# A change to a kernel

A Trainium2 kernel in raw Bass. Each change is traced through the code before it is run; then its result is given, and at the end why.

## The inputs

From the reference program:

~~~python
kernel_name = 'mk_decoder_postln_d1_seqx_r8_6ca796'
~~~

The reference program's inputs, by name, type and shape:

~~~text
x: float32 [32, 128, 128]
ctx_1024: float32 [32, 128, 128]
mask_BxS2_bf0: bool [32, 128]
L0_attn_wq: float32 [128, 128]
L0_attn_wk: float32 [128, 128]
L0_attn_wv: float32 [128, 128]
L0_attn_wo: float32 [128, 128]
L0_xattn_Wq: float32 [128, 128]
L0_xattn_bq: float32 [128]
L0_xattn_Wk: float32 [128, 128]
L0_xattn_bk: float32 [128]
L0_xattn_Wv: float32 [128, 128]
L0_xattn_bv: float32 [128]
L0_ffn_Wr: float32 [8, 128]
L0_ffn_br: float32 [8]
L0_ffn_W1: float32 [8, 512, 128]
L0_ffn_b1: float32 [8, 512]
L0_ffn_W2: float32 [8, 128, 512]
L0_ffn_b2: float32 [8, 128]
L0_ffn_gamma: float32 [128]
L0_ffn_beta: float32 [128]
~~~

## The kernel

This version passes the check below. Parts that the changes do not touch are left out, as marked.

~~~python
from contextlib import ExitStack
import concourse.bass as bass
from concourse import mybir
def decoder_layer(nc, x, ctx_1024, mask, wq, wk, wv, wo, Wq, bq, Wk, bk, Wv, bv,
                  Wr, br, W1, b1, W2, b2, gamma, beta, out):
    F32, BF16, F16 = mybir.dt.float32, mybir.dt.bfloat16, mybir.dt.float16
    U8, U32, I32 = mybir.dt.uint8, mybir.dt.uint32, mybir.dt.int32
    ALU, ACT, AX = mybir.AluOpType, mybir.ActivationFunctionType, mybir.AxisListType
    B, P, D = x.shape
    H, HD = 16, D // 16
    E, F = W1.shape[0], W1.shape[1]
    FC = F // P
    TB = 4
    T = B // TB
    NT = TB * P
    HS = 32
    HG = D // HS
    X_SCALE = 8.0
    NEG = -1e30
    ROUND = 1.5 * 2.0 ** 23
    A_STEPS, B_STEPS, C_STEPS = 86, 64, 96
    CREDIT = 16
    ctx = ExitStack()
    with ctx:
        def sb(name, shape, dt=F32):
            return ctx.enter_context(nc.sbuf_tensor(name, shape, dt))
        counters = []
        def sem(name):
            s = ctx.enter_context(nc.semaphore(name))
            counters.append(s)
            return s
        def after(eng, s, n):
            eng.wait_ge(s, n + CREDIT)
        def after_dma(eng, s, n):
            eng.wait_ge(s, 16 * (n + CREDIT))
        class Chain:
            def __init__(self, eng, s):
                self.eng, self.s, self.n, self.turn = eng, s, 0, 0
            def __call__(self, instruction):
                instruction.then_inc(self.s, 1)
                self.n += 1
            def settle(self):
                self.eng.wait_ge(self.s, self.n + self.turn)
        X = sb("X", [P, B, D])
        Y = sb("Y", [P, B, D])
# ... lines 46 to 53 left out
        W_T = sb("W_T", [P, 3, D])
        b_qkv = sb("b_qkv", [P, 3, D])
# ... lines 56 to 74 left out
        ident = sb("ident", [P, P])
        ident16 = sb("ident16", [P, P], BF16)
        ones = sb("ones", [P, P])
        sel = sb("sel", [3 * E, E, P], BF16)
        diag = sb("diag", [3 * E, 3, E])
        half = sb("half", [P, B])
        mask8 = sb("mask8", [B, P], U8)
        mask_f = sb("mask_f", [B, P])
        mask_neg = sb("mask_neg", [P, B])
# ... lines 84 to 86 left out
        PS = ctx.enter_context(nc.psum_tensor("PS", [P, 8, 512], F32))
        x_in = ctx.enter_context(nc.semaphore("x_in"))
        w_in = ctx.enter_context(nc.semaphore("w_in"))
        xw_in = ctx.enter_context(nc.semaphore("xw_in"))
        ffn_in = ctx.enter_context(nc.semaphore("ffn_in"))
        out_done = ctx.enter_context(nc.semaphore("out_done"))
        consts = ctx.enter_context(nc.semaphore("consts"))
        prep_pe = ctx.enter_context(nc.semaphore("prep_pe"))
        prep_dve = ctx.enter_context(nc.semaphore("prep_dve"))
        prep_act = ctx.enter_context(nc.semaphore("prep_act"))
        prep_pool = ctx.enter_context(nc.semaphore("prep_pool"))
        w_abs_ready = ctx.enter_context(nc.semaphore("w_abs_ready"))
        w_split = ctx.enter_context(nc.semaphore("w_split"))
        b1_psum = ctx.enter_context(nc.semaphore("b1_psum"))
        dve_chain = ctx.enter_context(nc.semaphore("dve_chain"))
        act_chain = ctx.enter_context(nc.semaphore("act_chain"))
        pool_chain = ctx.enter_context(nc.semaphore("pool_chain"))
# ... lines 104 to 139 left out
        yq_f = sb("yq_f", [P, TB, D])
# ... lines 141 to 149 left out
        shuffle = nc.dram_tensor("shuffle", [B, H, P, HD], F32, kind="Internal").ap()
# ... lines 151 to 174 left out
        cs = sb("cs", [P, TB, D])
        x1T = sb("x1T", [P, TB, P])
        cT = sb("cT", [P, TB, P])
        Qa = sb("Qa", [P, 4, H, HS])
        Ka = sb("Ka", [P, 4, H, HS])
        Va = sb("Va", [P, 8, H, HD + 1])
        QT = sb("QT", [P, 2, HG, P])
        KT = sb("KT", [P, 4, HG, P])
        QmT = sb("QmT", [P, 2, HG, P])
        m2 = sb("m2", [P, 4, H])
        PT = W1_raw[:].rearrange("p (a h) q -> p a h q", a=2)
        sum2 = sb("sum2", [P, H])
        rsum2 = sb("rsum2", [P, H])
        att2 = sb("att2", [P, TB, D])
        z2 = sb("z2", [P, TB, D])
        bn2 = sb("bn2", [P, TB, 6])
        mv2 = sb("mv2", [P, TB, 2])
        ve2 = sb("ve2", [P, TB])
        rstd2 = sb("rstd2", [P, TB])
# ... lines 194 to 197 left out
        x1T_ready = sem("x1T_ready")
        cT_ready = sem("cT_ready")
        proj_psum = sem("proj_psum")
        qkva_ready = sem("qkva_ready")
        qT_psum = sem("qT_psum")
        kT_psum = sem("kT_psum")
        qT_ready = sem("qT_ready")
        kT_ready = sem("kT_ready")
        score_psum = sem("score_psum")
        max_done = sem("max_done")
        m_ready = sem("m_ready")
        qmT_psum = sem("qmT_psum")
        qmT_ready = sem("qmT_ready")
        scoreT_psum = sem("scoreT_psum")
        p_ready = sem("p_ready")
        pv_psum = sem("pv_psum")
        att_ready = sem("att_ready")
        ve2_ready = sem("ve2_ready")
        rstd2_ready = sem("rstd2_ready")
# ... lines 217 to 270 left out
        stored = sem("stored")
        def bc(ap, n):
            return ap.unsqueeze(2).broadcast_to((ap.shape[0], ap.shape[1], n))
        def batch(t, i):
            return bass.ds(TB * t + i, 1)
        def tile(t):
            return bass.ds(TB * t, TB)
        def turns(eng, lag, body, chain=None, steps=0):
            for u in range(lag):
                body(u, u % 2, lambda l, u=u: 0 <= u - l < T)
            with eng.Fori(0, (T - lag) // 2) as pair:
                if chain:
                    first = chain.n
                    chain.turn = pair * steps
                for v in range(2):
                    body(2 * pair + (lag + v), (lag + v) % 2, lambda l: True)
            if chain:
                made = chain.n - first
                assert made == steps, f"the loop makes {made} steps"
                chain.turn = 0
                chain.n += made * ((T - lag) // 2 - 1)
            for u in range(T, T + lag):
                body(u, u % 2, lambda l, u=u: 0 <= u - l < T)
        NC = E * FC
        def prepared(g):
            return (1, g + 2) if g + 2 < E else (0, g + 2 - E)
        block = ctx.enter_context(nc.Block())
        def bcast_dma(eng, dst, src, s):
            eng.dma_start(dst, src.rearrange("(a n) -> a n", a=1).broadcast_to((P, src.shape[0]))).then_inc(s, 16)
        @block.sync
        def _(sp):
# ... lines 302 to 322 left out
            bcast_dma(sp, bet[:], beta, ffn_in)
            def a_turn(u, parity, there):
                for j in range(TB):
                    l, i = divmod(j - 2, TB)
# ... lines 327 to 345 left out
        def _(pool):
# ... lines 347 to 349 left out
            ch(pool.memset(sel[:], 1.0))
            pool.memset(ones[:], 1.0).then_inc(consts, 1)
            pool.memset(half[:], -0.5).then_inc(consts, 1)
            ch.settle()
            for m in (ident, ident16):
                pool.affine_select(out=m[:], in_=m[:], compare_op=ALU.not_equal, fill=1.0, base=0,
                                   pattern=[[-1, P]], channel_multiplier=1).then_inc(consts, 1)
            pool.iota(eiota[:], pattern=[[0, TB], [1, E]], base=0, channel_multiplier=0,
                      allow_small_or_imprecise_dtypes=True).then_inc(consts, 1)
            ch(pool.memset(diag[:], 0.0))
            ch.settle()
# ... lines 361 to 366 left out
            ch(pool.tensor_tensor(diag[:, 0, :], diag[:, 0, :], diag[:, 2, :], ALU.add))
            ch.settle()
            pool.tensor_tensor(sel[:], bc(diag[:, 0, :], P), sel[:], ALU.mult).then_inc(consts, 1)
            ch(pool.memset(Qa[:], 0.0))
            ch(pool.memset(Ka[:], 0.0))
            ch.settle()
            pool.memset(Qa[:, :, :, HD + 1], 1.0).then_inc(consts, 1)
            pool.memset(Ka[:, :, :, HD], 1.0).then_inc(consts, 1)
            pool.memset(Va[:, :, :, HD], 1.0).then_inc(consts, 1)
            pool.memset(xa[:, :, D - 1], 1.0).then_inc(consts, 1)
            pool.wait_ge(prep_dve, 3)
            pool.tensor_tensor(rms1[:], ssq1[:], half[:], ALU.pow).then_inc(prep_pool, 1)
            pool.wait_ge(w_abs_ready, 1)
            pool.partition_all_reduce(w_top_abs[:], w_top_abs[:], P, bass.bass_isa.ReduceOp.max).then_inc(prep_pool, 1)
            def a_turn(u, parity, there):
                for j in range(TB):
                    k = TB * u + j
# ... lines 384 to 401 left out
                    if j == 3 and there(1):
                        after(pool, ms2_ready, u)
                        pool.tensor_tensor(rms2[:], ms2[:], half[:, 0:TB], ALU.pow).then_inc(rms2_ready, 1)
                    if j == 2 and there(2):
                        after(pool, ve1_ready, u - 1)
                        pool.tensor_tensor(rstd1[:], ve1[:], half[:, 0:TB], ALU.pow).then_inc(rstd1_ready, 1)
            turns(pool, 2, a_turn)
            def b_turn(u, parity, there):
                if there(0):
                    after(pool, x1_ready, u + 1)
                    after(pool, x1T_psum, u)
                    pool.tensor_copy(x1s[:], X[:, tile(u), :]).then_inc(x1s_ready, 1)
                if there(2):
                    after(pool, ve2_ready, u - 1)
                    pool.tensor_tensor(rstd2[:], ve2[:], half[:, 0:TB], ALU.pow).then_inc(rstd2_ready, 1)
            turns(pool, 2, b_turn)
            def c_turn(u, parity, there):
                for n in range(NC):
                    if n % FC == 2:
                        split_tile, e = prepared(n // FC)
                        if there(split_tile):
                            i = E * (u - split_tile) + e
                            after(pool, xe_ready, i + 1)
                            after(pool, h_psum, FC * (i - 3))
                            pool.tensor_tensor(spare_pool[:], half[:, 0:1], half[:, 0:1], ALU.mult)
                            pch(pool.tensor_scalar(x_hi[:, e % 4, :], xe[:, e % 2, :], 1.0, None, ALU.mult))
                            pch.settle()
                            pool.tensor_tensor(x_lo[:, e % 4, :], xe[:, e % 2, :], x_hi[:, e % 4, :],
                                               ALU.subtract).then_inc(xsplit_ready, 1)
                    if n == 7 and there(2):
                        after(pool, ve3_ready, u - 1)
                        pool.tensor_tensor(rstd3[:], ve3[:], half[:, 0:TB], ALU.pow).then_inc(rstd3_ready, 1)
                    if n == 15 and there(2):
                        after(pool, ve4_ready, u - 1)
                        pool.tensor_tensor(rstd4[:], ve4[:], half[:, 0:TB], ALU.pow).then_inc(rstd4_ready, 1)
            pch = ch
            turns(pool, 2, c_turn, ch, 2 * E)
        @block.tensor
        def _(pe):
            pe.wait_ge(consts, 10)
            pe.wait_ge(prep_dve, 1)
            pe.matmul(PS[:, 0, 0:4], ones[:], w_abs[:], start=True, stop=True).then_inc(prep_pe, 1)
            pe.transpose(PS[:, 1, 0:B], mask_f[:], ident[0:B, 0:B]).then_inc(prep_pe, 1)
            pe.wait_ge(prep_dve, 4)
            for n in range(4):
# ... lines 447 to 452 left out
            pe.wait_ge(ffn_in, 16 * 10)
            pe.transpose(PS[:, 7, 0:E * FC], b1_rows[:], ident[0:E * FC, 0:E * FC]).then_inc(b1_psum, 1)
            pe.wait_ge(prep_dve, 7)
            for g in range(E * FC // 4):
# ... lines 457 to 461 left out
                last.then_inc(prep_pe, 1)
            pe.transpose(PS[:, 6, 0:E], Wr_raw[:], ident[0:E, 0:E]).then_inc(prep_pe, 1)
            pe.wait_ge(prep_act, 12)
            pe.wait_ge(w_split, E)
            def a_turn(u, parity, there):
                if there(0):
                    after(pe, xq_ready, u + 1)
# ... lines 469 to 473 left out
                def project(j):
                    if there(0):
                        after(pe, qkv_ready, TB * u + j - 1)
                        pe.matmul(PS[:, 1 + j % 2, 0:3 * D], xqT[:, j, :],
                                  w_intT[:, 0:3, :].rearrange("p a d -> p (a d)"),
                                  start=True, stop=True).then_inc(qkv_psum, 1)
                project(0)
                project(1)
# ... lines 482 to 498 left out
            def b_turn(u, parity, there):
                if there(0):
                    after(pe, x1s_ready, u + 1)
                    after(pe, qmT_ready, TB * u - 3)
                    for i in range(TB):
                        last = pe.transpose(PS[:, 4, i * P:(i + 1) * P], x1s[:, i, :], ident[:])
                    last.then_inc(x1T_psum, 1)
                    after_dma(pe, ctx_in, u + 1)
                    after(pe, kT_ready, TB * u - 1)
                    for i in range(TB):
                        last = pe.transpose(PS[:, 5, i * P:(i + 1) * P], cs[:, i, :], ident[:])
                    last.then_inc(cT_psum, 1)
                for j in range(TB):
                    k = TB * u + j
                    l, i = divmod(j - 2, TB)
                    if there(-l):
                        after(pe, qT_ready, k - 1)
                        after(pe, kT_ready, k - 1)
                        for a in range(2):
                            after(pe, p_ready, 2 * (k - 5) + a + 1)
                            after(pe, max_done, 2 * (k - 3) + a + 1)
                            for g in range(HG):
                                for h in (2 * a, 2 * a + 1):
                                    rows = slice(HS * h, HS * h + HS)
                                    last = pe.matmul(PS[:, h, g * P:(g + 1) * P], QT[rows, i % 2, g, :],
                                                     KT[rows, i, g, :], start=True, stop=True)
                            last.then_inc(score_psum, 1)
                    if there(0):
                        if j == 0:
                            after(pe, x1T_ready, u + 1)
                            after(pe, cT_ready, u + 1)
                        after(pe, qkva_ready, k)
                        pe.matmul(PS[:, 6, 0:D], x1T[:, j, :], W_T[:, 0, :], start=True, stop=True)
                        pe.matmul(PS[:, 6, D:3 * D], cT[:, j, :], W_T[:, 1:3, :].rearrange("p a d -> p (a d)"),
                                  start=True, stop=True).then_inc(proj_psum, 1)
                    l, i = divmod(j - 1, TB)
                    if there(-l):
                        after(pe, qkva_ready, k)
                        after(pe, qmT_ready, k - 3)
                        after(pe, kT_ready, k - 1)
                        for g in range(HG):
                            last = pe.transpose(PS[:, 4, g * P:(g + 1) * P],
                                                Qa[:, i, g * HG:(g + 1) * HG, :].rearrange("p h r -> p (h r)"), ident[:])
                        last.then_inc(qT_psum, 1)
                        for g in range(HG):
                            last = pe.transpose(PS[:, 5, g * P:(g + 1) * P],
                                                Ka[:, i, g * HG:(g + 1) * HG, :].rearrange("p h r -> p (h r)"), ident[:])
                        last.then_inc(kT_psum, 1)
                    l, i = divmod(j - 3, TB)
                    if there(-l):
                        after(pe, m_ready, k - 2)
                        after(pe, qT_ready, k if there(-((j - 1) // TB)) else B)
                        after(pe, qmT_ready, k - 3)
                        for g in range(HG):
                            last = pe.transpose(PS[:, 4, g * P:(g + 1) * P],
                                                Qa[:, i, g * HG:(g + 1) * HG, :].rearrange("p h r -> p (h r)"), ident[:])
                        last.then_inc(qmT_psum, 1)
                    l, i = divmod(j - 4, TB)
                    if there(-l):
                        after(pe, qmT_ready, k - 3)
                        for a in range(2):
                            after(pe, max_done, 2 * (k - 2) + a + 1 if there(-((j - 2) // TB)) else 2 * B)
                            after(pe, p_ready, 2 * (k - 5) + a + 1)
                            for g in range(HG):
                                for h in (2 * a, 2 * a + 1):
                                    rows = slice(HS * h, HS * h + HS)
                                    last = pe.matmul(PS[:, h, g * P:(g + 1) * P], KT[rows, i, g, :],
                                                     QmT[rows, i % 2, g, :], start=True, stop=True)
                            last.then_inc(scoreT_psum, 1)
                    l, i = divmod(j - 5, TB)
                    if there(-l):
                        after(pe, p_ready, 2 * (k - 4))
                        after(pe, att_ready, k - 5)
                        for h in range(H):
                            last = pe.matmul(PS[:, 7, h * (HD + 1):(h + 1) * (HD + 1)], PT[:, i % 2, h, :],
                                             Va[:, (TB * parity + j - 5) % 8, h, :], start=True, stop=True)
                        last.then_inc(pv_psum, 1)
            turns(pe, 2, b_turn)
            after(pe, att_ready, B)
            def c_turn(u, parity, there):
                def down(n, lag):
                    i = NC * (u - lag) + n
                    after(pe, h_lo_ready, i + 1)
                    o = PS[:, 4 + (parity - lag) % 2, :]
                    pe.matmul(o, W2_hi[:, n, :], h_hi[:, n % 4, :], start=False, stop=False)
                    pe.matmul(o, W2_hi[:, n, :], h_lo[:, n % 4, :], start=False, stop=False)
                    pe.matmul(o, W2_lo[:, n, :], h_hi[:, n % 4, :], start=False,
                              stop=(n == NC - 1)).then_inc(down_done, 1)
                for n in range(NC):
# ... lines 588 to 592 left out
                    if there(1):
# ... lines 594 to 600 left out
                        pe.matmul(PS[:, n % 4, :], W1_lo[:, n, :], x_hi[:, e % 4, :], start=False,
                                  stop=True).then_inc(h_psum, 1)
                    if n < 2:
                        if there(2):
# ... lines 605 to 643 left out
        def _(act):
# ... lines 645 to 656 left out
            act.wait_ge(prep_pe, 13)
            act.copy(Wr_T[:], PS[:, 6, 0:E]).then_inc(prep_act, 1)
            act.wait_ge(prep_dve, 6)
            def a_turn(u, parity, there):
                if there(0):
                    after(act, xqT_psum, u + 1)
                    after(act, qkv_psum, TB * u)
                    act.copy(xqT[:].rearrange("p a d -> p (a d)"), PS[:, 0, 0:256].bitcast(BF16)).then_inc(xqT_ready, 1)
                for j in range(TB):
                    if there(0):
                        k = TB * u + j
                        after(act, qkv_psum, k + 1)
                        after(act, av_prod, k - 1)
                        act.copy(qkv[:, j % 2, :], PS[:, 1 + j % 2, 0:3 * D]).then_inc(qkv_ready, 1)
                    l, i = divmod(j - 1, TB)
                    l = -l
                    if there(l):
# ... lines 674 to 676 left out
                        act.activation(E1[:, i % 2, :], S1d[:, i % 2, :], ACT.Exp,
                                       scale=c_qk[:, batch(u - l, i)]).then_inc(e1_ready, 1)
                    if j == 3 and there(1):
                        after_dma(act, y_in, TB * u)
                        after(act, ms2_ready, u - 1)
                        act.activation(ysq[:], Y[:, tile(u - 1), :], ACT.Square).then_inc(ysq_ready, 1)
                    if j == 1 and there(2):
                        after(act, yqT_psum, u - 1)
                        after(act, wo_psum, u - 2)
                        act.copy(yqT[:].rearrange("p a d -> p (a d)"), PS[:, 3, 0:256].bitcast(BF16)).then_inc(yqT_ready, 1)
            turns(act, 2, a_turn)
            def b_turn(u, parity, there):
                if there(0):
                    after(act, x1T_psum, u + 1)
                    after(act, proj_psum, TB * u)
                    act.copy(x1T[:].rearrange("p a d -> p (a d)"), PS[:, 4, :]).then_inc(x1T_ready, 1)
                    after(act, cT_psum, u + 1)
                    act.copy(cT[:].rearrange("p a d -> p (a d)"), PS[:, 5, :]).then_inc(cT_ready, 1)
                for j in range(TB):
                    k = TB * u + j
                    l, i = divmod(j - 1, TB)
                    if there(-l):
                        after(act, qT_psum, k)
                        after(act, score_psum, 2 * (k - 2))
                        act.copy(QT[:, i % 2, :, :].rearrange("p a d -> p (a d)"), PS[:, 4, :]).then_inc(qT_ready, 1)
                        after(act, kT_psum, k)
                        after(act, scoreT_psum, 2 * (k - 4))
                        act.copy(KT[:, i, :, :].rearrange("p a d -> p (a d)"), PS[:, 5, :]).then_inc(kT_ready, 1)
                    l, i = divmod(j - 3, TB)
                    if there(-l):
                        after(act, qmT_psum, k - 2)
                        act.copy(QmT[:, i % 2, :, :].rearrange("p a d -> p (a d)"), PS[:, 4, :]).then_inc(qmT_ready, 1)
                    l, i = divmod(j - 4, TB)
                    if there(-l):
                        after(act, pv_psum, k - 5)
                        for a in range(2):
                            after(act, scoreT_psum, 2 * (k - 4) + a + 1)
                            act.activation(PT[:, i % 2].rearrange("p (g h) q -> p h g q", g=HG)[:, 2 * a:2 * a + 2],
                                           PS[:, 2 * a:2 * a + 2, :].rearrange("p h (g q) -> p h g q", g=HG),
                                           ACT.Exp, scale=HD ** -0.5).then_inc(p_ready, 1)
            turns(act, 2, b_turn)
            def c_turn(u, parity, there):
                for n in range(NC):
                    if there(1):
                        i = NC * (u - 1) + n
                        after(act, h_psum, i + 1)
                        after(act, down_done, i - 3)
                        act.activation(h_hi[:, n % 4, :], PS[:, n % 4, :], ACT.Relu).then_inc(h_hi_ready, 1)
                    if n == 2 and there(2):
                        after(act, down_done, NC * (u - 1))
                        after(act, y3_psum, u - 2)
                        act.activation(oT, PS[:, 4 + parity, :], ACT.Copy, scale=o_scale[:]).then_inc(oT_ready, 1)
                    if n == 9 and there(0):
                        after(act, xaT_psum, u + 1)
                        after(act, xe_ready, E * (u - 1))
                        act.activation(xaT[:, parity, :], PS[:, 7, :], ACT.Copy, scale=X_SCALE).then_inc(xaT_ready, 1)
                    if n == 17 and there(0):
                        after(act, gap_ready, u + 1)
                        act.activation(eg[:], gap[:], ACT.Exp, scale=1 / X_SCALE).then_inc(eg_ready, 1)
                    if n == 23 and there(0):
                        after(act, rwT_psum, u + 1)
                        act.copy(rwT[:, parity, :], PS[0:3 * E, 7, 0:256].bitcast(BF16)).then_inc(rwT_ready, 1)
            turns(act, 2, c_turn)
        @block.vector
        def _(dve):
            ch = Chain(dve, dve_chain)
            step, settle = ch, ch.settle
            def settle_apart():
                settle()
                dve.memset(spare[:], 0.0)
            dve.wait_ge(w_in, 16 * 5)
            step(dve.tensor_copy(mask_f[:], mask8[:]))
            settle()
            dve.tensor_reduce(w_abs[:], w_raw[:], AX.X, ALU.add, apply_absolute_value=True).then_inc(prep_dve, 1)
            dve.wait_ge(x_in, 64)
            dve.tensor_reduce(amax1[:], X[:], AX.X, ALU.max, apply_absolute_value=True).then_inc(prep_dve, 1)
            dve.wait_ge(prep_act, 1)
            step(dve.tensor_reduce(ssq1[:], sq_all[:], AX.X, ALU.add))
            settle()
            dve.tensor_scalar(ssq1[:], ssq1[:], 1.0 / D, 1e-6, ALU.mult, ALU.add).then_inc(prep_dve, 1)
            dve.wait_ge(prep_pe, 2)
            step(dve.tensor_scalar(w_mean[:], PS[:, 0, 0:4], 1.0 / (D * D), 1e-5, ALU.mult, ALU.max))
# ... lines 759 to 829 left out
            def norm_stats(z, bn, mv, ve, ready):
                for i in range(TB):
                    step(dve.bn_stats(bn[:, i, :], z[:, i, :]))
                settle_apart()
                for i in range(TB):
                    step(dve.bn_aggr(mv[:, i, :], bn[:, i, :]))
                settle()
                dve.tensor_scalar(ve[:], mv[:, :, 1], 1e-5, None, ALU.add).then_inc(ready, 1)
            def norm_apply(o, z, mv, rstd):
                for i in range(TB):
                    last = dve.tensor_scalar(o(i), z[:, i, :], mv[:, i, 0:1], rstd[:, i:i + 1], ALU.subtract, ALU.mult)
                    if i < TB - 1:
                        step(last)
                return last
            def a_turn(u, parity, there):
# ... lines 845 to 851 left out
                for j in range(TB):
# ... lines 853 to 882 left out
                    if j == 3 and there(1):
# ... lines 884 to 887 left out
                        settle()
                        dve.tensor_scalar(ms2[:], ssq2[:], 1.0 / D, 1e-6, ALU.mult, ALU.add).then_inc(ms2_ready, 1)
                    if j == 0 and there(2):
                        after(dve, rms2_ready, u - 1)
# ... lines 892 to 903 left out
                        settle()
                        dve.tensor_scalar(yq[:], yq_g[:], ROUND, -ROUND, ALU.add, ALU.add).then_inc(yq_ready, 1)
                    if j == 2 and there(2):
                        after(dve, wo_psum, u - 1)
# ... lines 908 to 913 left out
                    if j == 3 and there(2):
                        after(dve, rstd1_ready, u - 1)
                        norm_apply(lambda i: X[:, batch(u - 2, i), :], z1, mv1, rstd1).then_inc(x1_ready, 1)
            turns(dve, 2, a_turn, ch, A_STEPS)
            def b_turn(u, parity, there):
                for j in range(TB):
                    k = TB * u + j
                    l, i = divmod(j - 2, TB)
                    if there(-l):
                        for a in range(2):
                            after(dve, score_psum, 2 * (k - 2) + a + 1)
                            dve.tensor_reduce(m2[:, i, :].rearrange("p (g h) -> p h g", g=HG)[:, 2 * a:2 * a + 2],
                                              PS[:, 2 * a:2 * a + 2, :].rearrange("p h (g t) -> p h g t", g=HG),
                                              AX.X, ALU.max).then_inc(max_done, 1)
                        after(dve, max_done, 2 * (k - 1))
                        dve.tensor_scalar(Qa[:, i, :, HD], m2[:, i, :], -1.0, -0.1 * NEG, ALU.mult,
                                          ALU.min).then_inc(m_ready, 1)
                    if there(0):
                        after(dve, proj_psum, k + 1)
                        after(dve, qmT_psum, k - 3)
                        after(dve, pv_psum, k - 7)
                        p = PS[:, 6, 0:3 * D].rearrange("p (a h d) -> p a h d", a=3, h=H)
                        bb = b_qkv[:].rearrange("p a (h d) -> p a h d", h=H)
                        step(dve.tensor_tensor(Qa[:, j, :, 0:HD], p[:, 0], bb[:, 0], ALU.add))
                        step(dve.tensor_tensor(Va[:, TB * parity + j, :, 0:HD], p[:, 2], bb[:, 2], ALU.add))
                        step(dve.tensor_scalar(Ka[:, j, :, HD + 1], ones[:, 0:H], mask_neg[:, batch(u, j)], None, ALU.mult))
                        dve.tensor_tensor(Ka[:, j, :, 0:HD], p[:, 1], bb[:, 1], ALU.add).then_inc(qkva_ready, 1)
                    l, i = divmod(j - 6, TB)
                    if there(-l):
                        after(dve, pv_psum, k - 5)
                        o = PS[:, 7, 0:H * (HD + 1)].rearrange("p (h d) -> p h d", h=H)
                        step(dve.tensor_scalar(sum2[:], o[:, :, HD], 1e-30, None, ALU.max))
                        settle()
                        step(dve.reciprocal(rsum2[:], sum2[:]))
                        settle()
                        dve.tensor_tensor(att2[:, i, :].rearrange("p (h d) -> p h d", h=H), o[:, :, 0:HD],
                                          bc(rsum2[:], HD), ALU.mult).then_inc(att_ready, 1)
                    if j == 1 and there(2):
                        after(dve, att_ready, TB * (u - 1))
                        step(dve.tensor_tensor(z2[:], att2[:], X[:, tile(u - 2), :], ALU.add))
                        settle()
                        norm_stats(z2, bn2, mv2, ve2, ve2_ready)
                    if j == 3 and there(2):
                        after(dve, rstd2_ready, u - 1)
                        norm_apply(lambda i: X[:, batch(u - 2, i), :], z2, mv2, rstd2).then_inc(x2_ready, 1)
            turns(dve, 2, b_turn, ch, B_STEPS)
            after(dve, x2_ready, T)
            gb = gam[:].unsqueeze(1).broadcast_to((P, TB, D))
            be = bet[:].unsqueeze(1).broadcast_to((P, TB, D))
            def c_turn(u, parity, there):
                for n in range(NC):
                    if there(1):
                        after(dve, h_hi_ready, NC * (u - 1) + n + 1)
                        dve.scalar_tensor_tensor(h_lo[:, n % 4, :], PS[:, n % 4, :], 0.0, h_hi[:, n % 4, :],
                                                 ALU.max, ALU.subtract).then_inc(h_lo_ready, 1)
                    if n % FC == 1:
                        lag, e = prepared(n // FC)
# ... lines 971 to 1044 left out
_INS = ["x", "ctx_1024", "mask_BxS2_bf0", "L0_attn_wq", "L0_attn_wk", "L0_attn_wv", "L0_attn_wo",
        "L0_xattn_Wq", "L0_xattn_bq", "L0_xattn_Wk", "L0_xattn_bk", "L0_xattn_Wv", "L0_xattn_bv",
        "L0_ffn_Wr", "L0_ffn_br", "L0_ffn_W1", "L0_ffn_b1", "L0_ffn_W2", "L0_ffn_b2", "L0_ffn_gamma", "L0_ffn_beta"]
def kernel(**inputs):
# ... lines 1049 to 1054 left out
    for name in _INS:
        a = _np.ascontiguousarray(inputs[name])
        arrays[f"in_{name}_dram"] = a
        args.append(nc.dram_tensor(f"in_{name}_dram", a.shape, _mybir.dt.from_np(a.dtype), kind="ExternalInput").ap())
    args.append(nc.dram_tensor("out_dram", inputs["x"].shape, _mybir.dt.float32, kind="ExternalOutput").ap())
# ... lines 1060 to 1063 left out
~~~

## The check

Each version is built for the chip and then run in the instruction-level simulator with its race detector on. The run must end, and the outputs must be finite and agree with the reference within bounds. A version can fail by a data race, a semaphore race, a deadlock, NaN or inf, wrong values, a read of memory that it has not written, or a refusal by the build. The simulator fills memory that was never written with NaN and refuses most reads of bytes that still belong to an earlier tile.

## Change 1, to the kernel above

~~~diff
--- before.py
+++ after.py
@@ -13,12 +13,13 @@
     TB = 4
     T = B // TB
     NT = TB * P
-    HS = 32
-    HG = D // HS
+    HS = 64
+    HR = P // HS
+    HG = H // HR
     X_SCALE = 8.0
     NEG = -1e30
     ROUND = 1.5 * 2.0 ** 23
-    A_STEPS, B_STEPS, C_STEPS = 86, 64, 96
+    A_STEPS, B_STEPS, C_STEPS = 86, 80, 96
     CREDIT = 16
     ctx = ExitStack()
     with ctx:
@@ -175,18 +176,21 @@
         cs = sb("cs", [P, TB, D])
         x1T = sb("x1T", [P, TB, P])
         cT = sb("cT", [P, TB, P])
-        Qa = sb("Qa", [P, 4, H, HS])
-        Ka = sb("Ka", [P, 4, H, HS])
+        qk_f = sb("qk_f", [P, 2, 2, D])
+        qk_rest = sb("qk_rest", [P, 2, D])
+        QK = sb("QK", [P, 4, 2, H, HS], BF16)
         Va = sb("Va", [P, 8, H, HD + 1])
-        QT = sb("QT", [P, 2, HG, P])
-        KT = sb("KT", [P, 4, HG, P])
-        QmT = sb("QmT", [P, 2, HG, P])
-        m2 = sb("m2", [P, 4, H])
+        QT = sb("QT", [P, 2, HG, P], BF16)
+        KT = sb("KT", [P, 4, HG, P], BF16)
+        QmT = sb("QmT", [P, 2, HG, P], BF16)
+        m2 = sb("m2", [P, H])
+        m_neg = sb("m_neg", [P, H])
+        m_rest = sb("m_rest", [P, 1, H])
         PT = W1_raw[:].rearrange("p (a h) q -> p a h q", a=2)
         sum2 = sb("sum2", [P, H])
         rsum2 = sb("rsum2", [P, H])
         att2 = sb("att2", [P, TB, D])
-        z2 = sb("z2", [P, TB, D])
+        z2 = yq_f
         bn2 = sb("bn2", [P, TB, 6])
         mv2 = sb("mv2", [P, TB, 2])
         ve2 = sb("ve2", [P, TB])
@@ -198,7 +202,9 @@
         x1T_ready = sem("x1T_ready")
         cT_ready = sem("cT_ready")
         proj_psum = sem("proj_psum")
-        qkva_ready = sem("qkva_ready")
+        qkv_copied = sem("qkv_copied")
+        high_ready = sem("high_ready")
+        split_ready = sem("split_ready")
         qT_psum = sem("qT_psum")
         kT_psum = sem("kT_psum")
         qT_ready = sem("qT_ready")
@@ -291,6 +297,15 @@
                 chain.n += made * ((T - lag) // 2 - 1)
             for u in range(T, T + lag):
                 body(u, u % 2, lambda l, u=u: 0 <= u - l < T)
+        def slots(j, side, first, end, by=1):
+            return QK[:, j, side, :, 0:6 * HD].rearrange("p h (s d) -> p h s d", d=HD)[:, :, first:end:by, :]
+        def heads(ap):
+            return ap.rearrange("p (h d) -> p h d", h=H)
+        def banks(a):
+            return PS[:, 2 * a:2 * a + 2, :]
+        def half_heads(ap, a):
+            pat = "p (g r) q -> p r g q" if len(ap.shape) == 3 else "p (g r) -> p r g"
+            return ap[:, 8 * a:8 * a + 8].rearrange(pat, r=HR)
         NC = E * FC
         def prepared(g):
             return (1, g + 2) if g + 2 < E else (0, g + 2 - E)
@@ -367,11 +382,10 @@
             ch(pool.tensor_tensor(diag[:, 0, :], diag[:, 0, :], diag[:, 2, :], ALU.add))
             ch.settle()
             pool.tensor_tensor(sel[:], bc(diag[:, 0, :], P), sel[:], ALU.mult).then_inc(consts, 1)
-            ch(pool.memset(Qa[:], 0.0))
-            ch(pool.memset(Ka[:], 0.0))
+            ch(pool.memset(QK[:], 0.0))
             ch.settle()
-            pool.memset(Qa[:, :, :, HD + 1], 1.0).then_inc(consts, 1)
-            pool.memset(Ka[:, :, :, HD], 1.0).then_inc(consts, 1)
+            pool.memset(QK[:, :, 0, :, 6 * HD + 3], 1.0).then_inc(consts, 1)
+            pool.memset(QK[:, :, 1, :, 6 * HD:6 * HD + 3], 1.0).then_inc(consts, 1)
             pool.memset(Va[:, :, :, HD], 1.0).then_inc(consts, 1)
             pool.memset(xa[:, :, D - 1], 1.0).then_inc(consts, 1)
             pool.wait_ge(prep_dve, 3)
@@ -411,10 +425,32 @@
                     after(pool, x1_ready, u + 1)
                     after(pool, x1T_psum, u)
                     pool.tensor_copy(x1s[:], X[:, tile(u), :]).then_inc(x1s_ready, 1)
-                if there(2):
-                    after(pool, ve2_ready, u - 1)
-                    pool.tensor_tensor(rstd2[:], ve2[:], half[:, 0:TB], ALU.pow).then_inc(rstd2_ready, 1)
-            turns(pool, 2, b_turn)
+                for j in range(TB):
+                    k = TB * u + j
+                    if there(0):
+                        after(pool, split_ready, k)
+                        after(pool, high_ready, k + 1)
+                        for side in range(2):
+                            ch(pool.tensor_tensor(heads(qk_rest[:, side]), heads(qk_f[:, j % 2, side]),
+                                                  slots(j, side, 4, 5)[:, :, 0, :], ALU.subtract))
+                        ch.settle()
+                        pool.tensor_tensor(QK[:, j, 1, :, 6 * HD + 3], ones[:, 0:H],
+                                           mask_neg[:, batch(u, j)].broadcast_to((P, H)), ALU.mult)
+                        for side, (first, end, by) in enumerate(((1, 4, 2), (0, 2, 1))):
+                            for s in range(first, end, by):
+                                ch(pool.tensor_scalar(slots(j, side, s, s + 1)[:, :, 0, :],
+                                                      heads(qk_rest[:, side]), 1.0, None, ALU.mult))
+                        ch.settle()
+                        for side, low in enumerate((5, 2)):
+                            last = pool.tensor_tensor(slots(j, side, low, low + 1)[:, :, 0, :], heads(qk_rest[:, side]),
+                                                      slots(j, side, 1, 2)[:, :, 0, :], ALU.subtract)
+                            if side == 0:
+                                ch(last)
+                        last.then_inc(split_ready, 1)
+                    if j == 2 and there(2):
+                        after(pool, ve2_ready, u - 1)
+                        pool.tensor_tensor(rstd2[:], ve2[:], half[:, 0:TB], ALU.pow).then_inc(rstd2_ready, 1)
+            turns(pool, 2, b_turn, ch, 2 * TB * 7)
             def c_turn(u, parity, there):
                 for n in range(NC):
                     if n % FC == 2:
@@ -499,7 +535,7 @@
             def b_turn(u, parity, there):
                 if there(0):
                     after(pe, x1s_ready, u + 1)
-                    after(pe, qmT_ready, TB * u - 3)
+                    after(pe, qT_ready, TB * u - 1)
                     for i in range(TB):
                         last = pe.transpose(PS[:, 4, i * P:(i + 1) * P], x1s[:, i, :], ident[:])
                     last.then_inc(x1T_psum, 1)
@@ -508,6 +544,19 @@
                     for i in range(TB):
                         last = pe.transpose(PS[:, 5, i * P:(i + 1) * P], cs[:, i, :], ident[:])
                     last.then_inc(cT_psum, 1)
+                def spread(bank, j, side, ready):
+                    for g in range(HG):
+                        last = pe.transpose(PS[:, bank, g * 64:(g + 1) * 64].bitcast(BF16),
+                                            QK[:, j, side, HR * g:HR * g + HR, :].rearrange("p h r -> p (h r)"),
+                                            ident16[:])
+                    last.then_inc(ready, 1)
+                def half_scores(a, left, right, ready):
+                    for g in range(HG // 2):
+                        for r in range(HR):
+                            rows = slice(HS * r, HS * r + HS)
+                            last = pe.matmul(PS[:, 2 * a + r, g * P:(g + 1) * P], left[rows, HG // 2 * a + g, :],
+                                             right[rows, HG // 2 * a + g, :], start=True, stop=True)
+                    last.then_inc(ready, 1)
                 for j in range(TB):
                     k = TB * u + j
                     l, i = divmod(j - 2, TB)
@@ -517,62 +566,51 @@
                         for a in range(2):
                             after(pe, p_ready, 2 * (k - 5) + a + 1)
                             after(pe, max_done, 2 * (k - 3) + a + 1)
-                            for g in range(HG):
-                                for h in (2 * a, 2 * a + 1):
-                                    rows = slice(HS * h, HS * h + HS)
-                                    last = pe.matmul(PS[:, h, g * P:(g + 1) * P], QT[rows, i % 2, g, :],
-                                                     KT[rows, i, g, :], start=True, stop=True)
-                            last.then_inc(score_psum, 1)
+                            half_scores(a, QT[:, i % 2], KT[:, i], score_psum)
                     if there(0):
                         if j == 0:
                             after(pe, x1T_ready, u + 1)
                             after(pe, cT_ready, u + 1)
-                        after(pe, qkva_ready, k)
+                        after(pe, qkv_copied, k)
                         pe.matmul(PS[:, 6, 0:D], x1T[:, j, :], W_T[:, 0, :], start=True, stop=True)
                         pe.matmul(PS[:, 6, D:3 * D], cT[:, j, :], W_T[:, 1:3, :].rearrange("p a d -> p (a d)"),
                                   start=True, stop=True).then_inc(proj_psum, 1)
-                    l, i = divmod(j - 1, TB)
-                    if there(-l):
-                        after(pe, qkva_ready, k)
-                        after(pe, qmT_ready, k - 3)
-                        after(pe, kT_ready, k - 1)
-                        for g in range(HG):
-                            last = pe.transpose(PS[:, 4, g * P:(g + 1) * P],
-                                                Qa[:, i, g * HG:(g + 1) * HG, :].rearrange("p h r -> p (h r)"), ident[:])
-                        last.then_inc(qT_psum, 1)
-                        for g in range(HG):
-                            last = pe.transpose(PS[:, 5, g * P:(g + 1) * P],
-                                                Ka[:, i, g * HG:(g + 1) * HG, :].rearrange("p h r -> p (h r)"), ident[:])
-                        last.then_inc(kT_psum, 1)
                     l, i = divmod(j - 3, TB)
                     if there(-l):
                         after(pe, m_ready, k - 2)
-                        after(pe, qT_ready, k if there(-((j - 1) // TB)) else B)
+                        after(pe, qT_ready, k - 1 if there(-((j - 2) // TB)) else B)
                         after(pe, qmT_ready, k - 3)
-                        for g in range(HG):
-                            last = pe.transpose(PS[:, 4, g * P:(g + 1) * P],
-                                                Qa[:, i, g * HG:(g + 1) * HG, :].rearrange("p h r -> p (h r)"), ident[:])
-                        last.then_inc(qmT_psum, 1)
-                    l, i = divmod(j - 4, TB)
+                        spread(4, i, 0, qmT_psum)
+                    l, i = divmod(j - 1, TB)
                     if there(-l):
-                        after(pe, qmT_ready, k - 3)
-                        for a in range(2):
+                        after(pe, split_ready, k)
+                        after(pe, kT_ready, k - 1)
+                        spread(5, i, 1, kT_psum)
+                    def half_outputs(a):
+                        l, i = divmod(j - 5, TB)
+                        if there(-l):
+                            after(pe, p_ready, 2 * (k - 5) + a + 1)
+                            after(pe, att_ready, k - 5)
+                            for h in range(8 * a, 8 * a + 8):
+                                last = pe.matmul(PS[:, 7, h * (HD + 1):(h + 1) * (HD + 1)], PT[:, i % 2, h, :],
+                                                 Va[:, (TB * parity + j - 5) % 8, h, :], start=True, stop=True)
+                            if a == 1:
+                                last.then_inc(pv_psum, 1)
+                    def half_shifted(a):
+                        l, i = divmod(j - 4, TB)
+                        if there(-l):
+                            after(pe, qmT_ready, k - 3)
                             after(pe, max_done, 2 * (k - 2) + a + 1 if there(-((j - 2) // TB)) else 2 * B)
                             after(pe, p_ready, 2 * (k - 5) + a + 1)
-                            for g in range(HG):
-                                for h in (2 * a, 2 * a + 1):
-                                    rows = slice(HS * h, HS * h + HS)
-                                    last = pe.matmul(PS[:, h, g * P:(g + 1) * P], KT[rows, i, g, :],
-                                                     QmT[rows, i % 2, g, :], start=True, stop=True)
-                            last.then_inc(scoreT_psum, 1)
-                    l, i = divmod(j - 5, TB)
+                            half_scores(a, KT[:, i], QmT[:, i % 2], scoreT_psum)
+                    half_outputs(0)
+                    half_shifted(0)
+                    l, i = divmod(j - 1, TB)
                     if there(-l):
-                        after(pe, p_ready, 2 * (k - 4))
-                        after(pe, att_ready, k - 5)
-                        for h in range(H):
-                            last = pe.matmul(PS[:, 7, h * (HD + 1):(h + 1) * (HD + 1)], PT[:, i % 2, h, :],
-                                             Va[:, (TB * parity + j - 5) % 8, h, :], start=True, stop=True)
-                        last.then_inc(pv_psum, 1)
+                        after(pe, qmT_ready, k - 2)
+                        spread(4, i, 0, qT_psum)
+                    half_shifted(1)
+                    half_outputs(1)
             turns(pe, 2, b_turn)
             after(pe, att_ready, B)
             def c_turn(u, parity, there):
@@ -694,26 +732,32 @@
                     act.copy(cT[:].rearrange("p a d -> p (a d)"), PS[:, 5, :]).then_inc(cT_ready, 1)
                 for j in range(TB):
                     k = TB * u + j
+                    if there(0):
+                        after(act, qkv_copied, k + 1)
+                        after(act, qmT_psum, k - 3)
+                        act.copy(slots(j, 0, 0, 5, 2), heads(qk_f[:, j % 2, 0]).unsqueeze(2).broadcast_to((P, H, 3, HD)))
+                        act.copy(slots(j, 1, 3, 6), heads(qk_f[:, j % 2, 1]).unsqueeze(2).broadcast_to((P, H, 3, HD))
+                                 ).then_inc(high_ready, 1)
+                    l, i = divmod(j - 3, TB)
+                    if there(-l):
+                        after(act, qmT_psum, k - 2)
+                        act.copy(QmT[:, i % 2].rearrange("p a d -> p (a d)"), PS[:, 4, :].bitcast(BF16)
+                                 ).then_inc(qmT_ready, 1)
+                    def half_exp(a):
+                        l, i = divmod(j - 4, TB)
+                        if there(-l):
+                            after(act, pv_psum, k - 5)
+                            after(act, scoreT_psum, 2 * (k - 4) + a + 1)
+                            act.activation(half_heads(PT[:, i % 2], a), banks(a).rearrange("p r (g q) -> p r g q", q=P),
+                                           ACT.Exp, scale=HD ** -0.5).then_inc(p_ready, 1)
+                    half_exp(0)
                     l, i = divmod(j - 1, TB)
                     if there(-l):
                         after(act, qT_psum, k)
                         after(act, score_psum, 2 * (k - 2))
-                        act.copy(QT[:, i % 2, :, :].rearrange("p a d -> p (a d)"), PS[:, 4, :]).then_inc(qT_ready, 1)
-                        after(act, kT_psum, k)
-                        after(act, scoreT_psum, 2 * (k - 4))
-                        act.copy(KT[:, i, :, :].rearrange("p a d -> p (a d)"), PS[:, 5, :]).then_inc(kT_ready, 1)
-                    l, i = divmod(j - 3, TB)
-                    if there(-l):
-                        after(act, qmT_psum, k - 2)
-                        act.copy(QmT[:, i % 2, :, :].rearrange("p a d -> p (a d)"), PS[:, 4, :]).then_inc(qmT_ready, 1)
-                    l, i = divmod(j - 4, TB)
-                    if there(-l):
-                        after(act, pv_psum, k - 5)
-                        for a in range(2):
-                            after(act, scoreT_psum, 2 * (k - 4) + a + 1)
-                            act.activation(PT[:, i % 2].rearrange("p (g h) q -> p h g q", g=HG)[:, 2 * a:2 * a + 2],
-                                           PS[:, 2 * a:2 * a + 2, :].rearrange("p h (g q) -> p h g q", g=HG),
-                                           ACT.Exp, scale=HD ** -0.5).then_inc(p_ready, 1)
+                        act.copy(QT[:, i % 2].rearrange("p a d -> p (a d)"), PS[:, 4, :].bitcast(BF16)
+                                 ).then_inc(qT_ready, 1)
+                    half_exp(1)
             turns(act, 2, b_turn)
             def c_turn(u, parity, there):
                 for n in range(NC):
@@ -918,26 +962,40 @@
             def b_turn(u, parity, there):
                 for j in range(TB):
                     k = TB * u + j
+                    def half_max(a):
+                        if there(-((j - 2) // TB)):
+                            after(dve, score_psum, 2 * (k - 2) + a + 1)
+                            dve.tensor_reduce(half_heads(m2[:], a), banks(a).rearrange("p r (g t) -> p r g t", t=P),
+                                              AX.X, ALU.max).then_inc(max_done, 1)
+                    half_max(0)
+                    if there(0):
+                        after(dve, proj_psum, k + 1)
+                        after(dve, pv_psum, k - 7)
+                        after(dve, split_ready, k - 1)
+                        p = PS[:, 6, 0:3 * D].rearrange("p (a d) -> p a d", a=3)
+                        step(dve.tensor_tensor(Va[:, TB * parity + j, :, 0:HD], heads(p[:, 2]), heads(b_qkv[:, 2]), ALU.add))
+                        dve.tensor_tensor(qk_f[:, j % 2], p[:, 0:2], b_qkv[:, 0:2], ALU.add).then_inc(qkv_copied, 1)
+                    half_max(1)
+                    l, i = divmod(j - 1, TB)
+                    if there(-l):
+                        after(dve, kT_psum, k)
+                        after(dve, scoreT_psum, 2 * (k - 4))
+                        dve.tensor_copy(KT[:, i].rearrange("p a d -> p (a d)"), PS[:, 5, :].bitcast(BF16)
+                                        ).then_inc(kT_ready, 1)
                     l, i = divmod(j - 2, TB)
                     if there(-l):
-                        for a in range(2):
-                            after(dve, score_psum, 2 * (k - 2) + a + 1)
-                            dve.tensor_reduce(m2[:, i, :].rearrange("p (g h) -> p h g", g=HG)[:, 2 * a:2 * a + 2],
-                                              PS[:, 2 * a:2 * a + 2, :].rearrange("p h (g t) -> p h g t", g=HG),
-                                              AX.X, ALU.max).then_inc(max_done, 1)
                         after(dve, max_done, 2 * (k - 1))
-                        dve.tensor_scalar(Qa[:, i, :, HD], m2[:, i, :], -1.0, -0.1 * NEG, ALU.mult,
-                                          ALU.min).then_inc(m_ready, 1)
-                    if there(0):
-                        after(dve, proj_psum, k + 1)
-                        after(dve, qmT_psum, k - 3)
-                        after(dve, pv_psum, k - 7)
-                        p = PS[:, 6, 0:3 * D].rearrange("p (a h d) -> p a h d", a=3, h=H)
-                        bb = b_qkv[:].rearrange("p a (h d) -> p a h d", h=H)
-                        step(dve.tensor_tensor(Qa[:, j, :, 0:HD], p[:, 0], bb[:, 0], ALU.add))
-                        step(dve.tensor_tensor(Va[:, TB * parity + j, :, 0:HD], p[:, 2], bb[:, 2], ALU.add))
-                        step(dve.tensor_scalar(Ka[:, j, :, HD + 1], ones[:, 0:H], mask_neg[:, batch(u, j)], None, ALU.mult))
-                        dve.tensor_tensor(Ka[:, j, :, 0:HD], p[:, 1], bb[:, 1], ALU.add).then_inc(qkva_ready, 1)
+                        parts3 = QK[:, i, 0, :, 6 * HD:6 * HD + 3]
+                        step(dve.tensor_scalar(m_neg[:], m2[:], -1.0, -0.1 * NEG, ALU.mult, ALU.min))
+                        settle()
+                        step(dve.tensor_copy(parts3[:, :, 0], m_neg[:]))
+                        settle()
+                        step(dve.tensor_tensor(m_rest[:, 0], m_neg[:], parts3[:, :, 0], ALU.subtract))
+                        settle()
+                        step(dve.tensor_copy(parts3[:, :, 1], m_rest[:, 0]))
+                        settle()
+                        dve.tensor_tensor(parts3[:, :, 2], m_rest[:, 0], parts3[:, :, 1], ALU.subtract
+                                          ).then_inc(m_ready, 1)
                     l, i = divmod(j - 6, TB)
                     if there(-l):
                         after(dve, pv_psum, k - 5)
~~~

### Trace

**Step 1, the hunks in order.**
- Constants: HS 64, HR 2, HG 8, B_STEPS 80.
- Buffers: Qa/Ka become QK in BF16 with new qk_f and qk_rest. QT/KT/QmT become BF16. m2 loses its batch index. m_neg and m_rest are new. z2 now names yq_f.
- Semaphores: qkva_ready goes; qkv_copied, high_ready and split_ready come through `sem`.
- Helpers: slots, heads, banks, half_heads.
- Pool: one QK memset, two column memsets, a splitting body, chain count `2 * TB * 7`.
- PE: spread and half_scores, qmT before kT, qT late, PV in halves (banks 0-5, 7).
- ACT: high copies, QmT, half exps, QT.
- DVE: half maxima, qk_f, KT copy, three-part maximum.

**Step 2, shapes.** The 128-column uses (`x1T`, the ident transposes) fit D = 128, so HD = 8. Slots fill columns 0-47, the maximum parts 48-50, and the one or mask is column 51 of 64. A spread writes `g * 64:(g + 1) * 64` fp32 columns, bitcast to 128 BF16; eight of these fill one 2 KiB bank. Input, ident16 and output are all BF16. `PS[:, 5, :].bitcast(BF16)` has 1024 elements, as does `KT[:, i]` (8 x 128). The high copies are [P,16,3,8] on both sides. Exp input and output are [P,2,4,128]. The maximum is [P,2,4] into `m2[:, 8a:8a+8]` as r, g. Everything agrees.

**Step 3, head mapping.** Does half a of the scores hold heads 8a..8a+7? Group 4a+g with row block r is head 8a+2g+r, stored in bank 2a+r at column 128g. `"p (g r) q -> p r g q"` gives the same head. PV half a reads `range(8 * a, 8 * a + 8)`. Could two row tiles write one bank, which the Trainium skill's PSUM page names as a collision? r chooses both the row tile and the bank, so they never share one.

**Step 4, arithmetic.** Query slots 0,2,4 are high, 1,3 middle, 5 low. Key slots 3,4,5 are high, 0,1 middle, 2 low. Products by slot: high·mid, mid·mid, high·low, mid·high, high·high, low·high. What is missing is of mid·low size, near fp32 rounding. Each low part subtracts slot 1, which is middle on both sides. The remainder subtracts slot 4, which is high on both sides. Query 48-50 times key ones adds -m; query 51 times the mask adds the mask. Columns 52-63 stay zero from the memset. The unshifted score picks up an older -m from four batches back. The removed code did so too, and the maximum is taken of that score while softmax ignores the shift, so three parts holding about 24 bits leave this behaviour numerically alike.

**Step 5, counts.** DVE per j: Va 1, maximum 4, att 2, making 28 per turn. z2 1, bn_stats 4, bn_aggr 4, apply 3 make 12. Twice 40 is 80. Pool per j: 2 remainders, 2+2 middles, 1 low = 7, so 56 per pair. consts still gets four increments after sel, so `wait_ge(consts, 10)` keeps its meaning and orders the QK memsets before proj, qkv_copied and the ACT writes.

**Step 6, QK reuse.** ACT writes batch k into slot j while PE may still read batch k-4. The last reader is the qmT spread in iteration k-1, count k-3; `after(act, qmT_psum, k - 3)` covers it, and the earlier kT and qT spreads lie before it on PE. Pool follows through `after(pool, high_ready, k + 1)`. With k = 4 the wait is 1, the qmT of batch 0. Columns 48-50 of batch k-2 are written after max_done 2(k-1), which follows the scores, hence the qT spread. The mask write has no increment, yet each Q7 core keeps its own order and the last op increments split_ready once all cores finish.

**Step 7, qk_f, qk_rest and the maxima.** DVE rewrites `qk_f[:, j % 2]` last used by batch k-2; `after(dve, split_ready, k - 1)` covers both Pool and ACT readers. Pool rewrites qk_rest after split_ready k. Each RAW pair in the Pool body has `ch.settle()` between. In the maximum chain, each write is settled before its reader, and m2 is rewritten an iteration after its settled reader.

**Step 8, bank 4.** The order is x1T, then qmT (k-3) and qT (k-1) each iteration.
- x1T at turn u follows qT batch 4u-2; the wait is qT_ready 4u-1.
- qmT waits qT_ready k-1. At u = T, j = 2 and 3 use B, which is the full count.
- qT waits qmT_ready k-2. When k = 2 there is no qmT, so who protects qT batch 0? The score block at j = 2 waits `after(pe, qT_ready, k - 1)`, value 1.

**Step 9, banks 5, 6, 0-3, 7.** kT waits kT_ready k-1, and the cT copy is covered at j = 0 by cT_ready. Bank 6 waits qkv_copied k, incremented after both DVE reads. Scores wait for exp k-5 and maxima k-3 of their half; shifted scores wait for maxima k-2 of that half. Bank 7 waits att_ready k-5 in both halves, and each PV matmul is its own group, so the second half's start harms nothing.

**Step 10, transposed operands.** QT's slot was scored as batch k-3; ACT waits score_psum 2(k-2). KT's slot held k-5; DVE waits scoreT_psum 2(k-4). QmT's slot held k-5, whose matmuls precede the qmT_psum increment on PE. PT waits pv_psum k-5, and Va pv_psum k-7.

**Step 11, a cycle?** In iteration k, PE scores use previous QT/KT; proj frees DVE to make qk_f; ACT then makes highs and QmT. PE's qmT needs m_ready from DVE k-1, and kT needs split batch k-1. PE half_outputs(0) waits for att batch k-6, which DVE makes in iteration k after the KT copy; that needs only kT, already issued, and older scoreT. The qT spread needs QmT, copied before half_exp(0). half_exp(1) follows QT, and half_shifted(1) follows qT. At j = 2 Pool needs ve2 from DVE j = 1, and DVE uses rstd2 at j = 3. Nothing circular. The drain at u = T, T+1 skips there(0) work on all engines alike.

**Step 12, alias, space and legality.** yq_f belongs to phase a. z2 is first written at u = 2 of phase b by DVE, after x1 outputs that depend on yq; a_turn's lines are partly left out. Growth is 36032 - 35072 = 960 bytes, and the total cannot be formed. Pool operands are all SBUF; narrow PSUM writes come only from PE transposes. c_turn's opening of banks 4 and 5 is partly left out, so its dependence on written bits cannot be followed.

**Step 13, weighing.** No fault is met in the printed lines. The riskiest new access is the qT spread into bank 4, now after qmT; `after(pe, qmT_ready, k - 2)` closes it, with the score block's qT_ready wait closing the first trips. The remaining doubt lies in the hidden lines and the space total. The forecast is a pass.

Verdict before the run: it passes the check (chance of passing: 85 in 100).

### Result

The version passed the check.

## Why change 1 passed

A near version failed with a data race:

~~~text
PsumBankConflict: PSUM bank conflict (core 0): PE WRITE(PS) and the earlier Activation READ(PS) both use PSUM bank 4, partitions 0-31, and nothing orders them: the earlier instruction is Activation instruction #309 and engine PE is only synchronized with Activation instructions through #308.
Prior Instruction I-5494 : ACT TensorCopy wait:S[qmT_psum]>=47 out=[dt.bfloat16@QmT_set:[[2048, 128], [1, 1024]]] in=[dt.bfloat16@PS_set+4096:[[8192, 128], [1, 1024]]]  update:S[qmT_ready]++1
[cut]
~~~

From that version to this one:

~~~diff
--- before.py
+++ after.py
@@ -580,4 +580,5 @@
                         after(pe, m_ready, k - 2)
                         after(pe, qT_ready, k - 1 if there(-((j - 2) // TB)) else B)
+                        after(pe, qmT_ready, k - 3)
                         spread(4, i, 0, qmT_psum)
                     l, i = divmod(j - 1, TB)
~~~

PSUM bank 4 is shared by the `x1T`, `qmT` and `qT` transposes. It is most exposed in the drain. In the loop, a `qT` spread separates two `qmT` spreads. ACT copies QmT before QT, so `after(pe, qT_ready, k - 1 ...)` also covers the older QmT copy.

The last `qT` spread is at k = B. The spreads at k = B + 1 and B + 2 are therefore consecutive `qmT` spreads. At k = B + 2 the `qT_ready` wait asks only for B, already met before the QmT copy of batch B - 2 has to finish. The `half_shifted` waits of iteration B + 1 ask for `qmT_ready` B - 2, one short. Only `after(pe, qmT_ready, k - 3)`, here B - 1, orders PE behind that copy.

The near version lacks exactly this line. Its message names the ACT QmT copy with `S[qmT_psum]>=47`. Less CREDIT 16 that is 31 = k - 2, so k = 33. This is the drain copy at B + 1, since `x` is [32, 128, 128] and so B is 32. The next PE write into bank 4 is then unordered.

The deciding rule comes from the message and the PSUM skill page: two engines on one bank and quadrant need ordering. The page adds that hardware does not arbitrate.

The trace in hindsight. The trace passed over the deciding wait: step 8 treats bank 4 but never states the qmT block's `qmT_ready` k - 3 wait. Its words "j = 2 and 3 use B, which is the full count" are false for j = 3: `divmod(0, TB)` gives l = 0, so no qmT spread runs there at u = T. At j = 2, B covers the QT copies and what ACT did before them, not the preceding QmT copy. Step 13 calls the qT spread riskiest, and the near run shows the qmT drain was the exposed place. The other counts recompute: 80, 56, 36032 and 35072 bytes. The result settles the space doubt and, in simulation, the left-out a_turn and c_turn lines on which step 12 left doubt.

To carry over. When several transposes share a PSUM bank and their order is changed, check the drain trips separately: once one user has stopped, its semaphore no longer covers the copy between two successive writes of another user.
